# AdaLN block: gated linear attention, latent causal attention, and top-1 expert MLP

A Trainium2 kernel in Tile, and a series of changes to it. Each change is traced through the code, then its result is given.

The kernel loads its constants and weights once, computes the modulation vectors in a setup pool, and then walks `B // 2` steps of two sequences, 512 tokens per step. Each step has three generators, `gla`, `attention` and `moe`, whose pieces are sorted by start time into `order`, so that parts of neighbouring steps interleave. The matmuls of the steps write PSUM through two pools of four banks, `ps_sc` and `ps_ge`; VectorE and ScalarE evacuate them, GpSimd takes SBUF-only elementwise work, and DMAs are issued from the sync, scalar and gpsimd queues. In `attention` the negated row maxima are split into two bf16 parts, turned by a transpose and added to the transposed scores by a matmul with `sel`, so that `AF.Exp` reads score minus maximum. The tracked reads and writes of each tile, and the slots of each tag, order all engines.

## The inputs

The reference program's inputs, by name, type and shape:

~~~text
L0_attn_x: float32 [32, 256, 128]
L0_attn_Wq: float32 [128, 128]
L0_attn_Wk: float32 [128, 128]
L0_attn_Wv: float32 [128, 256]
L0_attn_Wg: float32 [128, 256]
L0_attn_gk_w1: float32 [128, 16]
L0_attn_gk_w2: float32 [16, 128]
L0_attn_gk_b2: float32 [128]
L0_attn_g_norm_w: float32 [64]
L0_attn_Wo: float32 [256, 128]
L0_ffn_norm1_w: float32 [128]
L0_ffn_norm2_w: float32 [128]
L0_ffn_Wq: float32 [128, 128]
L0_ffn_Wdkv: float32 [64, 128]
L0_ffn_Wuk: float32 [128, 64]
L0_ffn_Wuv: float32 [128, 64]
L0_ffn_Wo: float32 [128, 128]
L0_ffn_ln_g: float32 [64]
L0_ffn_ln_b: float32 [64]
L0_ffn_gate_w: float32 [4, 128]
L0_ffn_gate_b: float32 [4]
L0_ffn_W1: float32 [4, 512, 128]
L0_ffn_b1: float32 [4, 512]
L0_ffn_W2: float32 [4, 128, 512]
L0_ffn_b2: float32 [4, 128]
L0_c: float32 [32, 128]
L0_wmod: float32 [128, 768]
~~~

## The kernel

This version passes the check below.

~~~python
from contextlib import ExitStack
import concourse.bass as bass
import concourse.tile as tile
from concourse import mybir
from concourse._compat import with_exitstack
F32 = mybir.dt.float32
BF16 = mybir.dt.bfloat16
AF = mybir.ActivationFunctionType
ALU = mybir.AluOpType
AX = mybir.AxisListType
PSUM = bass.MemoryType.PSUM
P = 128
L = 256
GH, GDK, GDV = 4, 32, 64
CH = 64
AH, AD = 16, 8
NE, FF = 4, 512
FC = FF // P
LAT = 64
NEG = -(2.0 ** 120)
T = 2 * L
NT = T // P
N_PARTS = {"gla": 17, "attention": 24, "moe": 21}
def bc(ap, at, n):
    out = ap.unsqueeze(at)
    shape = list(out.shape)
    shape[at] = n
    return out.to_broadcast(shape)
@with_exitstack
def adaln_block(ctx: ExitStack, tc: tile.TileContext, d, out):
    nc = tc.nc
    x_d = d["x"]
    B = x_d.shape[0]
    NSTEP = B // 2
    const = ctx.enter_context(tc.tile_pool(name="const", bufs=1))
    dram = ctx.enter_context(tc.tile_pool(name="dram", bufs=1, space=bass.MemoryType.DRAM))
    nc.scalar.preload_act_table_set("natural_log_exp_and_others")
    def load(name, shape, eng):
        t = const.tile(list(shape), F32, tag="w_" + name, name="w_" + name)
        eng.dma_start(t, d[name])
        return t
    cs = const.tile([P, 1412], F32, name="w_consts")
    nc.sync.dma_start(cs[:, 0:896], d["consts"][:, 0:896])
    nc.sync.dma_start(cs[:, 896:1412], d["consts"][:, 1408:1924])
    ident = cs[:, 0:128]
    lu16 = cs[:, 128:256]
    su16 = cs[:, 256:384]
    cmask = cs[:, 384:512]
    bd = cs[:, 512:768]
    tri = cs[:, 768:896]
    cos, sin = cs[:, 896:1152], cs[:, 1152:1408]
    jm = cs[:, 1408:1412]
    cols = load("cols", [P, 21], nc.scalar)
    gnw, n1w, n2w = cols[:, 0:1], cols[:, 1:2], cols[:, 2:3]
    lng, lnb = cols[0:LAT, 3:4], cols[0:LAT, 4:5]
    b1 = cols[:, 5:21]
    gkb = load("gkb", [1, P], nc.scalar)
    a_wg = load("a_wg", [P, L], nc.scalar)
    a_wkv = load("a_wkv", [P, P + L], nc.scalar)
    a_wq = load("a_wq", [P, P], nc.scalar)
    a_wo = load("a_wo", [P, 2, P], nc.scalar)
    f_wq = load("f_wq", [P, 2, P], nc.scalar)
    f_wd = load("f_wd", [P, LAT], nc.scalar)
    f_wk = load("f_wk", [LAT, 2, P], nc.scalar)
    f_wv = load("f_wv", [LAT, P], nc.scalar)
    f_wo = const.tile([P, 2, P], F32, name="f_wo")
    nc.gpsimd.memset(f_wo, 0.0)
    for g in range(4):
        for i in range(2):
            r, hd = 32 * g + (AD + 1) * (1 - i), 4 * g + i
            for h in range(2):
                nc.scalar.dma_start(
                    f_wo[r : r + AD, h, :], d["f_wo"][(hd + 2 * h) * AD : (hd + 2 * h + 1) * AD, :]
                )
    gw = load("gw", [P, NE], nc.scalar)
    b2 = load("b2", [NE, P], nc.scalar)
    gbb = const.tile([P, NE], F32, name="gbb")
    nc.scalar.dma_start(gbb, d["gb"].partition_broadcast(P))
    eps5 = const.tile([P, 1], F32, name="eps5")
    nc.gpsimd.memset(eps5, 1e-5)
    eps6 = const.tile([P, 1], F32, name="eps6")
    nc.gpsimd.memset(eps6, 1e-6)
    one = const.tile([P, 1], F32, name="one")
    nc.gpsimd.memset(one, 1.0)
    ones_row = const.tile([1, P], F32, name="ones_row")
    nc.gpsimd.memset(ones_row, 1.0)
    pri = const.tile([P, NE], F32, name="pri")
    for e in range(NE):
        nc.gpsimd.memset(pri[:, e : e + 1], float(NE - e))
    identb = const.tile([P, P], BF16, name="identb")
    nc.vector.tensor_copy(identb, ident)
    mask = const.tile([P, P], BF16, name="mask")
    nc.vector.tensor_copy(mask, tri)
    maskT = const.tile([P, P], BF16, name="maskT")
    nc.gpsimd.memset(maskT, 0.0)
    nc.gpsimd.affine_select(maskT, maskT, [[1, P]], ALU.is_ge, NEG, base=0, channel_multiplier=-1)
    selc = const.tile([P, 4], F32, name="selc")
    nc.vector.tensor_reduce(
        selc, ident.rearrange("p (g x j) -> p j g x", g=4, j=4)[:, :, :, 0:2], AX.XY, ALU.add
    )
    sel = const.tile([P, 4, P], BF16, name="sel")
    nc.vector.tensor_copy(sel, bc(selc, 2, P))
    nmx = [const.tile([P, 2, 4, 32], BF16, name=f"nmx{b}") for b in range(2)]
    for t in nmx:
        nc.gpsimd.memset(t, 0.0)
    vm = const.tile([P, NT, AH, 32], F32, name="vm")
    nc.gpsimd.memset(vm, 0.0)
    vm_pairs = vm.rearrange("p n (h i) c -> p (n h) (i c)", i=2)
    nc.gpsimd.memset(vm_pairs[:, :, 2 * AD + 1 : 2 * AD + 2], 1.0)
    nc.gpsimd.memset(vm_pairs[:, :, 32 + AD : 32 + AD + 1], 1.0)
    vm_values = vm_pairs[:, :, AD + 1 : AD + 47].rearrange("p n (i c) -> p n i c", c=23)
    vm_values = vm_values[:, :, :, 0:AD]
    def log_sigmoid(ls, z):
        nc.scalar.activation(ls, z, AF.Abs)
        nc.scalar.activation(ls, ls, AF.Exp, scale=-1.0)
        nc.scalar.activation(ls, ls, AF.Ln, bias=one)
        nc.vector.scalar_tensor_tensor(ls, z, 0.0, ls, ALU.min, ALU.subtract)
    saT = const.tile([P, B], F32, name="saT")
    caT = const.tile([P, B], F32, name="caT")
    w12 = const.tile([P, P], F32, name="w12")
    mod_d = dram.tile([B, 4 * P], F32, name="mod_d")
    with tc.tile_pool(name="setup", bufs=1) as setup, tc.tile_pool(
        name="setup_ps", bufs=1, space=PSUM
    ) as setup_ps:
        def temp(name, shape):
            return setup.tile(list(shape), F32, tag=name, name=name)
        cT, wmod = temp("cT", [P, B]), temp("wmod", [P, 6 * P])
        gk1T, gk2 = temp("gk1T", [16, P]), temp("gk2", [16, P])
        for t, n in ((cT, "cT"), (wmod, "wmod"), (gk1T, "gk1T"), (gk2, "gk2")):
            nc.gpsimd.dma_start(t, d[n])
        w12_ps = setup_ps.tile([P, P], F32, name="w12_ps")
        nc.tensor.matmul(w12_ps, lhsT=gk1T, rhs=gk2, start=True, stop=True)
        nc.vector.tensor_copy(w12, w12_ps)
        csl = temp("csl", [P, B])
        log_sigmoid(csl, cT)
        nc.scalar.activation(csl, csl, AF.Exp)
        scT = temp("scT", [P, B])
        nc.vector.tensor_mul(scT, cT, csl)
        modT_ps = setup_ps.tile([P, 2 * B], F32, name="modT_ps")
        for j in range(2):
            nc.tensor.matmul(
                modT_ps[:, j * B : (j + 1) * B], lhsT=wmod[:, j * P : (j + 1) * P], rhs=scT,
                start=True, stop=True,
            )
        nc.vector.tensor_copy(saT, modT_ps[:, 0:B])
        nc.vector.tensor_scalar(caT, modT_ps[:, B : 2 * B], 1.0, None, ALU.add)
        mod_ps = setup_ps.tile([B, 4 * P], F32, name="mod_ps")
        nc.tensor.matmul(mod_ps, lhsT=scT, rhs=wmod[:, 2 * P : 6 * P], start=True, stop=True)
        mrow = temp("mrow", [B, 4, P])
        for j in (0, 3):
            m = mod_ps[:, j * P : (j + 1) * P]
            mag = temp(f"mag{j}", [B, P])
            nc.scalar.activation(mag, m, AF.Abs)
            sg = temp(f"sg{j}", [B, P])
            nc.vector.tensor_scalar(sg, m, 0.0, 2.0, ALU.is_ge, ALU.mult)
            nc.vector.tensor_scalar(sg, sg, -1.0, None, ALU.add)
            nc.vector.scalar_tensor_tensor(mrow[:, j, :], mag, 0.25, sg, ALU.max, ALU.mult)
        nc.vector.tensor_copy(mrow[:, 1, :], mod_ps[:, P : 2 * P])
        nc.vector.tensor_scalar(mrow[:, 2, :], mod_ps[:, 2 * P : 3 * P], 1.0, None, ALU.add)
        nc.sync.dma_start(mod_d, mrow.rearrange("b k f -> b (k f)"))
    w1 = load("w1", [P, NE, FF], nc.scalar)
    w2 = load("w2", [P, NE, FC, P], nc.scalar)
    io = ctx.enter_context(tc.tile_pool(name="io", bufs=2))
    wk = ctx.enter_context(tc.tile_pool(name="wk", bufs=1))
    pp = ctx.enter_context(tc.tile_pool(name="pp", bufs=5))
    hp = ctx.enter_context(tc.tile_pool(name="hp", bufs=8))
    st = ctx.enter_context(tc.tile_pool(name="st", bufs=4))
    ps_sc = ctx.enter_context(tc.tile_pool(name="ps_sc", bufs=4, space=PSUM))
    ps_ge = ctx.enter_context(tc.tile_pool(name="ps_ge", bufs=4, space=PSUM))
    def ps(name):
        return ps_ge.tile([P, 512], F32, tag="ps", name=name)
    def sc(name):
        return ps_sc.tile([P, 512], F32, tag="sc", name=name)
    def rsqrt(v, n, eps, scale, name):
        r = st.tile([P, n], F32, tag=f"r{n}", name=name)
        nc.scalar.activation(r, v, AF.Ln, bias=eps, scale=scale)
        nc.scalar.activation(r, r, AF.Exp, scale=-0.5)
        return r
    def normalise(dst, src, name):
        s6 = st.tile([P, NT, 6], F32, tag="s6", name=f"s6{name}")
        mv = st.tile([P, NT, 2], F32, tag="mv", name=f"mv{name}")
        for i in range(NT):
            nc.vector.bn_stats(s6[:, i, :], src[:, i, :])
        for i in range(NT):
            nc.vector.bn_aggr(mv[:, i, :], s6[:, i, :])
        r = rsqrt(mv[:, :, 1], NT, eps5, 1.0, f"rs{name}")
        for i in range(NT):
            nc.vector.tensor_scalar(
                dst[:, i, :], src[:, i, :], mv[:, i, 0:1], r[:, i : i + 1], ALU.subtract, ALU.mult
            )
    def rms_normalise(dst, src, name):
        sq = wk.tile([P, NT, P], F32, tag="sq", name=f"sq{name}", bufs=2)
        nc.scalar.activation(sq, src, AF.Square)
        ss = st.tile([P, NT], F32, tag="ss", name=f"ss{name}")
        nc.vector.tensor_reduce(ss, sq, AX.X, ALU.add)
        r = rsqrt(ss, NT, eps6, 1.0 / P, f"rr{name}")
        for i in range(NT):
            nc.vector.tensor_scalar(dst[:, i, :], src[:, i, :], r[:, i : i + 1], None, ALU.mult)
    def transposed(src, name, width=P):
        pt = ps(f"tp{name}")
        for i in range(NT):
            nc.tensor.transpose(pt[0:width, i * P : (i + 1) * P], src[:, i, :], ident)
        return pt
    state = {}
    def fetch(s):
        xt = io.tile([P, NT, P], F32, tag="x", name=f"x{s}")
        nc.sync.dma_start(
            xt.rearrange("p (b i) f -> p b i f", b=2),
            x_d[2 * s : 2 * s + 2].rearrange("b (i p) f -> p b i f", p=P),
        )
        state[s] = {"x": xt}
    def fetch_mod(s, name, k, n):
        mod = io.tile([P, 2, n, P], F32, tag=f"mod_{name}", name=f"mod_{name}{s}")
        nc.sync.dma_start(
            mod.rearrange("p b k f -> p b (k f)"),
            mod_d[2 * s : 2 * s + 2, k * P : (k + n) * P].partition_broadcast(P),
        )
        return mod
    def gla(s):
        xt = state[s]["x"]
        ga = fetch_mod(s, "a", 0, 1)
        xh = wk.tile([P, NT, P], F32, tag="xn", name=f"xh{s}", bufs=2)
        normalise(xh, xt, f"a{s}")
        yield
        pt = transposed(xh, f"a{s}")
        hT = wk.tile([P, T], F32, tag="hT", name=f"hT{s}")
        for b in range(2):
            g = 2 * s + b
            nc.vector.tensor_scalar(
                hT[:, b * L : (b + 1) * L], pt[:, b * L : (b + 1) * L],
                caT[:, g : g + 1], saT[:, g : g + 1], ALU.mult, ALU.add,
            )
        yield
        z = ps(f"z{s}")
        nc.tensor.matmul(z, lhsT=ones_row, rhs=bc(gkb, 1, NT), start=True, stop=False)
        for i in range(NT):
            nc.tensor.matmul(
                z[:, i * P : (i + 1) * P], lhsT=hT[:, i * P : (i + 1) * P], rhs=w12,
                start=False, stop=(i == NT - 1),
            )
        ls = wk.tile([P, 512], F32, tag="ls", name=f"ls{s}")
        log_sigmoid(ls, z)
        yield
        sig = wk.tile([P, 2, 512], F32, tag="sig", name=f"sig{s}")
        for b in range(2):
            g_ps = ps(f"g{s}_{b}")
            for i in range(2):
                t0 = b * L + i * P
                nc.tensor.matmul(
                    g_ps[:, i * L : (i + 1) * L], lhsT=hT[:, t0 : t0 + P], rhs=a_wg,
                    start=True, stop=True,
                )
            log_sigmoid(sig[:, b, :], g_ps)
            nc.scalar.activation(sig[:, b, :], sig[:, b, :], AF.Exp)
            nc.vector.tensor_mul(sig[:, b, :], g_ps, sig[:, b, :])
            yield
        kv = wk.tile([P, NT, P + L], F32, tag="kv", name=f"kv{s}")
        for i in range(NT):
            kv_ps = ps(f"kv{s}_{i}")
            nc.tensor.matmul(
                kv_ps[:, 0 : P + L], lhsT=hT[:, i * P : (i + 1) * P], rhs=a_wkv,
                start=True, stop=True,
            )
            nc.scalar.copy(kv[:, i, :], kv_ps[:, 0 : P + L])
            if i % 2:
                yield
        rev = ps(f"rev{s}")
        nc.tensor.matmul(rev, lhsT=su16, rhs=ls, start=True, stop=True)
        bT = ps(f"bT{s}")
        for i in range(NT):
            nc.tensor.matmul(
                bT[:, i * P : (i + 1) * P], lhsT=ls[:, i * P : (i + 1) * P], rhs=lu16,
                start=True, stop=True,
            )
        kh = wk.tile([P, NT, P], F32, tag="kh", name=f"kh{s}")
        nc.scalar.activation(kh.rearrange("p i f -> p (i f)"), rev, AF.Exp)
        nc.gpsimd.tensor_mul(kh, kv[:, :, 0:P], kh)
        eb = wk.tile([P, T], F32, tag="eb", name=f"eb{s}")
        nc.scalar.activation(eb, bT, AF.Exp)
        kg = wk.tile([P, T], F32, tag="kg", name=f"kg{s}")
        nc.scalar.activation(kg, bT, AF.Exp, scale=-1.0)
        yield
        qT = ps(f"qT{s}")
        nc.tensor.matmul(qT, lhsT=a_wq, rhs=hT, start=True, stop=True)
        kT = ps(f"kT{s}")
        nc.tensor.matmul(kT, lhsT=a_wkv[:, 0:P], rhs=hT, start=True, stop=True)
        qg = wk.tile([P, T], F32, tag="qg", name=f"qg{s}")
        nc.vector.scalar_tensor_tensor(qg, qT, GDK ** -0.5, eb, ALU.mult, ALU.mult)
        nc.vector.tensor_mul(kg, kT, kg)
        yield
        hst = wk.tile([P, 3, 2, L], F32, tag="hst", name=f"hst{s}")
        for c in range(3):
            r0 = (c % 2) * CH
            u = ps(f"u{s}_{c}")
            for b in range(2):
                i = 2 * b + c // 2
                nc.tensor.matmul(
                    u[:, b * L : (b + 1) * L], lhsT=kh[r0 : r0 + CH, i, :],
                    rhs=kv[r0 : r0 + CH, i, P : P + L], start=True, stop=True,
                )
            if c == 0:
                nc.scalar.copy(hst[:, 0].rearrange("p b f -> p (b f)"), u)
            else:
                for b in range(2):
                    last = b * L + c * CH + CH - 1
                    nc.vector.scalar_tensor_tensor(
                        hst[:, c, b, :], hst[:, c - 1, b, :], eb[:, last : last + 1],
                        u[:, b * L : (b + 1) * L], ALU.mult, ALU.add,
                    )
            nc.gpsimd.tensor_mul(hst[:, c], hst[:, c], bc(bd, 1, 2))
        yield
        am = wk.tile([P, GH, NT, P], F32, tag="am", name=f"am{s}")
        a_ps = [sc(f"a{s}_{h}") for h in range(GH)]
        for i in range(NT):
            for h in range(GH):
                nc.tensor.matmul(
                    a_ps[h][:, i * P : (i + 1) * P],
                    lhsT=kg[h * GDK : (h + 1) * GDK, i * P : (i + 1) * P],
                    rhs=qg[h * GDK : (h + 1) * GDK, i * P : (i + 1) * P],
                    start=True, stop=True,
                )
        for h in range(GH):
            nc.vector.tensor_mul(
                am[:, h], a_ps[h].rearrange("p (i t) -> p i t", i=NT), bc(cmask, 1, NT)
            )
        yield
        ss = st.tile([P, 16], F32, tag="oss", name=f"oss{s}")
        op = []
        for b in range(2):
            o = ps(f"o{s}_{b}")
            for i in range(2):
                n = 2 * b + i
                for h in range(GH):
                    nc.tensor.matmul(
                        o[:, i * L + h * GDV : i * L + (h + 1) * GDV],
                        lhsT=am[:, h, n, :], rhs=kv[:, n, P + h * GDV : P + (h + 1) * GDV],
                        start=(i == 0 and h == 0), stop=False,
                    )
                for c in range(2 * i, 2 * i + 2):
                    if c == 0:
                        continue
                    r0 = (c % 2) * CH
                    nc.tensor.matmul(
                        o[r0 : r0 + CH, i * L : (i + 1) * L],
                        lhsT=qg[:, b * L + c * CH : b * L + (c + 1) * CH], rhs=hst[:, c - 1, b, :],
                        start=False, stop=(i == 1),
                    )
            osq = wk.tile([P, 512], F32, tag="sq", name=f"osq{s}_{b}", bufs=2)
            nc.scalar.activation(osq, o, AF.Square)
            nc.vector.tensor_reduce(
                ss[:, b * 8 : (b + 1) * 8], osq.rearrange("p (g e) -> p g e", e=GDV), AX.X, ALU.add
            )
            op.append(o)
            yield
        r = rsqrt(ss, 16, eps5, 1.0 / GDV, f"ro{s}")
        osb = wk.tile([P, 2, 512], F32, tag="osb", name=f"osb{s}")
        for b in range(2):
            nc.vector.tensor_mul(
                osb[:, b].rearrange("p (g e) -> p g e", e=GDV),
                op[b].rearrange("p (g e) -> p g e", e=GDV),
                bc(r[:, b * 8 : (b + 1) * 8], 2, GDV),
            )
            nc.gpsimd.tensor_mul(osb[:, b], osb[:, b], sig[:, b])
        yield
        oT = wk.tile([P, 2, 2, L], F32, tag="oT", name=f"oT{s}")
        for b in range(2):
            t_ps = ps(f"ot{s}_{b}")
            for c in range(2):
                for i in range(2):
                    nc.tensor.transpose(
                        t_ps[:, c * L + i * P : c * L + (i + 1) * P],
                        osb[:, b, i * L + c * P : i * L + (c + 1) * P], ident,
                    )
            nc.scalar.activation(oT[:, b].rearrange("p c t -> p (c t)"), t_ps, AF.Copy, scale=gnw)
            yield
        w_ps = ps(f"wo{s}")
        for b in range(2):
            for i in range(2):
                for c in range(2):
                    n = 2 * b + i
                    nc.tensor.matmul(
                        w_ps[:, n * P : (n + 1) * P], lhsT=oT[:, b, c, i * P : (i + 1) * P],
                        rhs=a_wo[:, c, :], start=(c == 0), stop=(c == 1),
                    )
        x1 = wk.tile([P, NT, P], F32, tag="x1", name=f"x1{s}", bufs=3)
        for b in range(2):
            nc.vector.tensor_mul(
                x1[:, 2 * b : 2 * b + 2, :],
                w_ps[:, b * L : (b + 1) * L].rearrange("p (i f) -> p i f", i=2),
                bc(ga[:, b, 0, :], 1, 2),
            )
        nc.gpsimd.tensor_add(x1, x1, xt)
        state[s]["x1"] = x1
    def attention(s):
        x1 = state[s]["x1"]
        mod = fetch_mod(s, "b", 1, 2)
        h2 = wk.tile([P, NT, P], F32, tag="h2", name=f"h2{s}")
        normalise(h2, x1, f"b{s}")
        h2v = h2.rearrange("p (b i) f -> p b i f", b=2)
        nc.gpsimd.tensor_mul(h2v, h2v, bc(mod[:, :, 1, :], 2, 2))
        nc.gpsimd.tensor_add(h2v, h2v, bc(mod[:, :, 0, :], 2, 2))
        yield
        xn = wk.tile([P, NT, P], F32, tag="xn", name=f"xn{s}", bufs=2)
        rms_normalise(xn, h2, f"b{s}")
        yield
        pt = transposed(xn, f"b{s}")
        xnT = wk.tile([P, T], F32, tag="xnT", name=f"xnT{s}")
        nc.scalar.activation(xnT, pt, AF.Copy, scale=n1w)
        yield
        def rotary(w, rhs, name, dst):
            parts = []
            for j, tab in enumerate((cos, sin)):
                r_ps = ps(f"{name}{j}")
                nc.tensor.matmul(r_ps, lhsT=w[:, j, :], rhs=rhs, start=True, stop=True)
                t = wk.tile([P, 2, L], F32, tag=f"rot{j}", name=f"rot{name}{j}")
                nc.vector.tensor_mul(t, r_ps.rearrange("p (b t) -> p b t", b=2), bc(tab, 1, 2))
                parts.append(t.rearrange("p b t -> p (b t)"))
            nc.gpsimd.tensor_add(dst, parts[0], parts[1])
        l_ps = ps(f"lat{s}")
        for i in range(NT):
            nc.tensor.matmul(
                l_ps[:, i * LAT : (i + 1) * LAT], lhsT=xnT[:, i * P : (i + 1) * P], rhs=f_wd,
                start=True, stop=True,
            )
        lat = wk.tile([P, NT, LAT], F32, tag="lat", name=f"latn{s}")
        normalise(lat, l_ps[:, 0 : NT * LAT].rearrange("p (i f) -> p i f", i=NT), f"l{s}")
        yield
        qT = wk.tile([P, T], F32, tag="aqT", name=f"aqT{s}")
        rotary(f_wq, xnT, f"q{s}_", qT)
        qm = wk.tile([P, 4, T], F32, tag="qm", name=f"qm{s}")
        for j in range(4):
            nc.vector.tensor_scalar(qm[:, j, :], qT, jm[:, j : j + 1], None, ALU.mult)
        yield
        pt = transposed(lat, f"l{s}", LAT)
        latT = wk.tile([LAT, T], F32, tag="latT", name=f"latT{s}")
        nc.vector.tensor_scalar(latT, pt[0:LAT, :], lng, lnb, ALU.mult, ALU.add)
        yield
        kT = wk.tile([P, T], F32, tag="akT", name=f"akT{s}")
        rotary(f_wk, latT, f"k{s}_", kT)
        km = wk.tile([P, 4, T], F32, tag="km", name=f"km{s}")
        for j in range(4):
            nc.vector.tensor_scalar(km[:, j, :], kT, jm[:, j : j + 1], None, ALU.mult)
        v_ps = ps(f"v{s}")
        for i in range(NT):
            nc.tensor.matmul(
                v_ps[:, i * P : (i + 1) * P], lhsT=latT[:, i * P : (i + 1) * P], rhs=f_wv,
                start=True, stop=True,
            )
        nc.scalar.copy(vm_values, v_ps.rearrange("p (n i e) -> p n i e", i=2, e=AD))
        attT = wk.tile([P, 2, T], F32, tag="attT", name=f"attT{s}")
        yield
        def masked_scores(b, qb, j0, per):
            n_k, t0 = qb + 1, b * L
            banks = [sc(f"s{s}_{b}{qb}{j0}_{g}") for g in range(4)]
            for g in range(4):
                last = banks[g].rearrange("p (a c k) -> p a c k", a=per, c=n_k)[:, :, qb, :]
                nc.tensor.matmul(
                    last, lhsT=identb, rhs=bc(mask, 1, per), start=True, stop=False,
                    skip_group_check=True,
                )
            for g in range(4):
                nc.tensor.matmul(
                    banks[g],
                    lhsT=qT[g * 32 : g * 32 + 32, t0 + qb * P : t0 + (qb + 1) * P],
                    rhs=km[g * 32 : g * 32 + 32, j0 : j0 + per, t0 : t0 + n_k * P],
                    start=False, stop=True, skip_group_check=True,
                )
            for g in range(4):
                nc.vector.tensor_reduce(
                    nm[b][:, qb, g, j0 : j0 + per], banks[g].rearrange("p (a k) -> p a k", a=per),
                    AX.X, ALU.max, negate=True,
                )
        def turned_maxima(b):
            nx = nmx[b]
            nc.vector.tensor_copy(nx[:, :, :, 0:4], nm[b])
            nc.vector.tensor_tensor(nx[:, :, :, 4:8], nm[b], nx[:, :, :, 0:4], ALU.subtract)
            t_ps = ps_ge.tile([P, 1024], BF16, tag="ps", name=f"nt{s}_{b}")
            for qb in range(2):
                nc.tensor.transpose(
                    t_ps[:, qb * P : (qb + 1) * P], nx[:, qb].rearrange("p g r -> p (g r)"), identb
                )
            nmT = wk.tile([P, L], BF16, tag="nmT", name=f"nmT{s}_{b}", bufs=2)
            nc.vector.tensor_copy(nmT, t_ps[:, 0:L])
            return nmT
        def probabilities(b, nmT, kb, j0):
            per, q0 = (2, 0) if kb == 0 else (4, P)
            t0, nq = b * L, L - q0
            banks = [sc(f"t{s}_{b}{kb}{j0}_{g}") for g in range(4)]
            for g in range(4):
                first = banks[g].rearrange("p (a q) -> p a q", a=per)[:, :, 0:P]
                nc.tensor.matmul(
                    first, lhsT=identb, rhs=bc(maskT, 1, per), start=True, stop=False,
                    skip_group_check=True,
                )
            for j in range(per):
                for g in range(4):
                    r = slice(g * 32, g * 32 + 8)
                    nc.tensor.matmul(
                        banks[g][:, j * nq : (j + 1) * nq], lhsT=sel[r, j0 + j, :],
                        rhs=nmT[r, q0:L], start=False, stop=False, skip_group_check=True,
                    )
            for g in range(4):
                r = slice(g * 32, g * 32 + 32)
                nc.tensor.matmul(
                    banks[g], lhsT=kT[r, t0 + kb * P : t0 + (kb + 1) * P],
                    rhs=qm[r, j0 : j0 + per, t0 + q0 : t0 + L],
                    start=False, stop=True, skip_group_check=True,
                )
            out = []
            for g in range(4):
                pT = pp.tile([P, 512], F32, tag="pT", name=f"pT{s}_{b}{kb}{j0}_{g}", bufs=12)
                nc.scalar.activation(pT, banks[g], AF.Exp, scale=AD ** -0.5)
                out.append(pT)
            return out
        def values(b, h, o, pair, later):
            for kb in range(2):
                for i in range(2):
                    for g in range(4):
                        hd = 4 * g + 2 * h + i
                        if kb == 0:
                            rhs, q0 = pair[g][:, i * L : (i + 1) * L], 0
                        else:
                            rhs, q0 = later[g][:, (2 * h + i) * P : (2 * h + i + 1) * P], P
                        nc.tensor.matmul(
                            o[32 * g : 32 * g + 32, h * L + q0 : (h + 1) * L],
                            lhsT=vm[:, 2 * b + kb, hd, :], rhs=rhs,
                            start=(h == 0 and kb == 0 and i == 0),
                            stop=(h == 1 and kb == 1 and i == 1), skip_group_check=True,
                        )
        def divided(b, o):
            sums = wk.tile([P, 512], F32, tag="sums", name=f"sums{s}_{b}")
            nc.vector.stream_shuffle(sums, o, [8] * 9 + [17] * 9 + [8] * 14)
            nc.vector.reciprocal(sums, sums)
            nc.vector.tensor_mul(
                attT[:, :, b * L : (b + 1) * L], o.rearrange("p (h q) -> p h q", h=2),
                sums.rearrange("p (h q) -> p h q", h=2),
            )
        nm = [
            st.tile([P, 2, 4, 4], F32, tag=f"nm{b}", name=f"nm{s}_{b}", bufs=2) for b in range(2)
        ]
        sets = [(0, 0, 4), (1, 0, 2), (1, 2, 2)]
        for x in sets:
            masked_scores(0, *x)
            yield
        nmT = turned_maxima(0)
        masked_scores(1, *sets[0])
        yield
        later = probabilities(0, nmT, 1, 0)
        yield
        masked_scores(1, *sets[1])
        yield
        pair = probabilities(0, nmT, 0, 0)
        yield
        masked_scores(1, *sets[2])
        yield
        nmT1 = turned_maxima(1)
        pair1 = probabilities(0, nmT, 0, 2)
        yield
        o = ps(f"ao{s}_0")
        values(0, 0, o, pair, later)
        yield
        later1 = probabilities(1, nmT1, 1, 0)
        yield
        values(0, 1, o, pair1, later)
        divided(0, o)
        yield
        pair = probabilities(1, nmT1, 0, 0)
        yield
        pair1 = probabilities(1, nmT1, 0, 2)
        yield
        o = ps(f"ao{s}_1")
        values(1, 0, o, pair, later1)
        yield
        values(1, 1, o, pair1, later1)
        divided(1, o)
        yield
        w_ps = ps(f"fo{s}")
        for i in range(NT):
            for h in range(2):
                nc.tensor.matmul(
                    w_ps[:, i * P : (i + 1) * P], lhsT=attT[:, h, i * P : (i + 1) * P],
                    rhs=f_wo[:, h, :], start=(h == 0), stop=(h == 1),
                )
        x3 = wk.tile([P, NT, P], F32, tag="x3", name=f"x3{s}", bufs=2)
        nc.vector.tensor_add(x3, w_ps.rearrange("p (i f) -> p i f", i=NT), h2)
        state[s]["x3"] = x3
    def moe(s):
        x1, x3 = (state[s][k] for k in ("x1", "x3"))
        gb = fetch_mod(s, "g", 3, 1)
        xn = wk.tile([P, NT, P], F32, tag="xn", name=f"xm{s}", bufs=2)
        rms_normalise(xn, x3, f"d{s}")
        yield
        pt = transposed(xn, f"d{s}")
        xT = wk.tile([P, T], F32, tag="xmT", name=f"xmT{s}")
        nc.scalar.activation(xT, pt, AF.Copy, scale=n2w)
        yield
        g_ps = ps(f"gate{s}")
        for i in range(NT):
            nc.tensor.matmul(
                g_ps[:, i * NE : (i + 1) * NE], lhsT=xT[:, i * P : (i + 1) * P], rhs=gw,
                start=True, stop=True,
            )
        lg = st.tile([P, NT, NE], F32, tag="lg", name=f"lg{s}")
        nc.vector.tensor_add(
            lg, g_ps[:, 0 : NT * NE].rearrange("p (i e) -> p i e", i=NT), bc(gbb, 1, NT)
        )
        mx = st.tile([P, NT], F32, tag="mx", name=f"mx{s}")
        nc.vector.tensor_reduce(mx, lg, AX.X, ALU.max)
        nc.vector.tensor_tensor(lg, lg, bc(mx, 2, NE), ALU.is_equal)
        nc.vector.tensor_mul(lg, lg, bc(pri, 1, NT))
        nc.vector.tensor_reduce(mx, lg, AX.X, ALU.max)
        oh = st.tile([P, NT, NE], F32, tag="oh", name=f"oh{s}")
        nc.vector.tensor_tensor(oh, lg, bc(mx, 2, NE), ALU.is_equal)
        acc = wk.tile([P, NT, P], F32, tag="acc", name=f"acc{s}")
        yield
        hidden = {}
        for e in range(NE + 1):
            if e < NE:
                hidden[e] = []
                for c in range(FC):
                    n = e * FC + c
                    h_ps = ps(f"h{s}_{n}")
                    nc.tensor.matmul(
                        h_ps, lhsT=w1[:, e, c * P : (c + 1) * P], rhs=xT, start=True, stop=True
                    )
                    ht = hp.tile([P, T], F32, tag="ht", name=f"ht{s}_{n}")
                    if n % 2:
                        nc.scalar.activation(ht, h_ps, AF.Relu, bias=b1[:, n : n + 1])
                    else:
                        nc.vector.tensor_scalar(
                            ht, h_ps, b1[:, n : n + 1], 0.0, ALU.add, ALU.max
                        )
                    hidden[e].append(ht)
                    if c % 2:
                        yield
            if e == 0:
                pt = transposed(oh, f"e{s}", NE)
                ohT = wk.tile([NE, T], F32, tag="ohT", name=f"ohT{s}")
                nc.vector.tensor_copy(ohT, pt[0:NE, :])
                yield
                b_ps = ps(f"b2{s}")
                for i in range(NT):
                    nc.tensor.matmul(
                        b_ps[:, i * P : (i + 1) * P], lhsT=ohT[:, i * P : (i + 1) * P], rhs=b2,
                        start=True, stop=True,
                    )
                nc.vector.tensor_add(acc, b_ps.rearrange("p (i f) -> p i f", i=NT), x3)
                continue
            hts = hidden.pop(e - 1)
            y = ps(f"y{s}_{e}")
            for i in range(NT):
                for c in range(FC):
                    nc.tensor.matmul(
                        y[:, i * P : (i + 1) * P], lhsT=hts[c][:, i * P : (i + 1) * P],
                        rhs=w2[:, e - 1, c, :], start=(c == 0), stop=(c == FC - 1),
                    )
                if i % 2:
                    yield
            for i in range(NT):
                nc.vector.scalar_tensor_tensor(
                    acc[:, i, :], y[:, i * P : (i + 1) * P], oh[:, i, e - 1 : e], acc[:, i, :],
                    ALU.mult, ALU.add,
                )
        accv = acc.rearrange("p (b i) f -> p b i f", b=2)
        nc.gpsimd.tensor_mul(accv, accv, bc(gb[:, :, 0, :], 2, 2))
        res = io.tile([P, NT, P], F32, tag="res", name=f"res{s}")
        nc.gpsimd.tensor_add(res, acc, x1)
        nc.sync.dma_start(
            out[2 * s : 2 * s + 2].rearrange("b (i p) f -> p b i f", p=P),
            res.rearrange("p (b i) f -> p b i f", b=2),
        )
        del state[s]
    order = []
    for s in range(NSTEP):
        order.append((s - 2.0, fetch, s, None))
        for part, start in ((gla, s - 1.3), (attention, float(s)), (moe, s + 1.35)):
            n, run = N_PARTS[part.__name__], part(s)
            order += [(start + i / n, part, s, run) for i in range(n)]
    order.sort(key=lambda x: x[0])
    for _, part, s, run in order:
        if run is None:
            part(s)
        else:
            next(run, None)
def _constants():
    import numpy as np
    a = np.arange(P)
    same = (a[:, None] // CH) == (a[None, :] // CH)
    upto = same & (a[:, None] <= a[None, :])
    after = same & (a[:, None] > a[None, :])
    bd = (a[:, None] // GDK) == (np.arange(L)[None, :] // GDV)
    tri = np.where(a[None, :] <= a[:, None], 0.0, NEG)
    half = AD // 2
    freq = (1.0 / np.float32(10000.0) ** (np.arange(half, dtype=np.float32) / np.float32(half)))
    ang = np.arange(L, dtype=np.float32)[None, :] * freq.astype(np.float32)[a % half][:, None]
    cos, sin = np.cos(ang.astype(np.float64)), np.sin(ang.astype(np.float64))
    sin = np.where((a % AD < half)[:, None], -sin, sin)
    sc = AD ** -0.5
    jm = (a[:, None] // AD) % 4 == np.arange(4)[None, :]
    parts = [np.eye(P), upto / 16.0, after / 16.0, upto, bd, tri, cos * sc, sin * sc, cos, sin, jm]
    return np.ascontiguousarray(np.concatenate(parts, axis=1).astype(np.float32))
def kernel(**inputs):
    import numpy as np
    import concourse.bacc as bacc
    from concourse.bass_utils import run_bass_kernel_spmd as run
    w = {k[3:]: np.asarray(v) for k, v in inputs.items()}
    swap = np.arange(P).reshape(AH, 2, AD // 2)[:, ::-1].reshape(P)
    def col(v):
        c = np.zeros((P, 1), v.dtype)
        c[: v.size, 0] = v
        return c
    wq, wk = w["ffn_Wq"], w["ffn_Wuk"]
    arrays = {
        "x": w["attn_x"],
        "cT": w["c"].T,
        "wmod": w["wmod"],
        "consts": _constants(),
        "cols": np.concatenate(
            [
                col(np.concatenate([w["attn_g_norm_w"]] * 2)), col(w["ffn_norm1_w"]),
                col(w["ffn_norm2_w"]), col(w["ffn_ln_g"]), col(w["ffn_ln_b"]),
                w["ffn_b1"].reshape(NE * FF // P, P).T,
            ],
            axis=1,
        ),
        "a_wq": w["attn_Wq"],
        "a_wkv": np.concatenate([w["attn_Wk"], w["attn_Wv"]], axis=1),
        "a_wg": w["attn_Wg"],
        "gk1T": w["attn_gk_w1"].T,
        "gk2": w["attn_gk_w2"],
        "gkb": w["attn_gk_b2"][None, :],
        "a_wo": w["attn_Wo"].reshape(2, P, P).transpose(1, 0, 2),
        "f_wq": np.stack([wq.T, wq[swap].T], axis=1),
        "f_wd": w["ffn_Wdkv"].T,
        "f_wk": np.stack([wk.T, wk[swap].T], axis=1),
        "f_wv": w["ffn_Wuv"].T,
        "f_wo": w["ffn_Wo"].T,
        "gw": w["ffn_gate_w"].T,
        "gb": w["ffn_gate_b"],
        "b2": w["ffn_b2"],
        "w1": w["ffn_W1"].transpose(2, 0, 1),
        "w2": w["ffn_W2"].reshape(NE, P, FF // P, P).transpose(3, 0, 2, 1),
    }
    arrays = {f"in_{k}": np.ascontiguousarray(v) for k, v in arrays.items()}
    nc = bacc.Bacc("TRN2", target_bir_lowering=False, num_devices=1)
    aps = {
        k[3:]: nc.dram_tensor(k, v.shape, mybir.dt.from_np(v.dtype), kind="ExternalInput").ap()
        for k, v in arrays.items()
    }
    shape = w["attn_x"].shape
    out = nc.dram_tensor("out_0", shape, F32, kind="ExternalOutput").ap()
    with tile.TileContext(nc) as tc:
        adaln_block(tc, aps, out)
    r = run(nc, [arrays], core_ids=[0])
    return r.results[0]["out_0"]
~~~

## The check

Each version is built for the chip and then run in the instruction-level simulator with its race detector on. The run must end, and the outputs must be finite and agree with the reference within bounds. A version can fail by a data race (a PSUM bank conflict among them), a semaphore race, a deadlock, NaN or inf, wrong values, a read of memory that it has not written, or a refusal by the build. The simulator fills memory that was never written with NaN and refuses most reads of bytes that still belong to an earlier tile. Tile gives a tile its slot at its first write; tiles of one tag take their slots in the order in which the code first writes them, while other ready work may be reordered; a deadlock over slots is found when the kernel is built.

## Change 1, to the kernel above

This one passes the check and is taken as given; some later changes start from it.

~~~diff
--- before.py
+++ after.py
@@ -710,6 +710,10 @@
         c[: v.size, 0] = v
         return c
     wq, wk = w["ffn_Wq"], w["ffn_Wuk"]
+    padded_wo = np.zeros((P, 2, P), w["ffn_Wo"].dtype)
+    for hd in range(AH):
+        r = 32 * (hd // 4) + (AD + 1) * (1 - hd % 2)
+        padded_wo[r : r + AD, hd % 4 // 2] = w["ffn_Wo"].T[hd * AD : (hd + 1) * AD]
     arrays = {
         "x": w["attn_x"],
         "cT": w["c"].T,
~~~

## Change 2, on top of change 1

~~~diff
--- before.py
+++ after.py
@@ -63,15 +63,7 @@
     f_wd = load("f_wd", [P, LAT], nc.scalar)
     f_wk = load("f_wk", [LAT, 2, P], nc.scalar)
     f_wv = load("f_wv", [LAT, P], nc.scalar)
-    f_wo = const.tile([P, 2, P], F32, name="f_wo")
-    nc.gpsimd.memset(f_wo, 0.0)
-    for g in range(4):
-        for i in range(2):
-            r, hd = 32 * g + (AD + 1) * (1 - i), 4 * g + i
-            for h in range(2):
-                nc.scalar.dma_start(
-                    f_wo[r : r + AD, h, :], d["f_wo"][(hd + 2 * h) * AD : (hd + 2 * h + 1) * AD, :]
-                )
+    f_wo = load("f_wo", [P, 2, P], nc.scalar)
     gw = load("gw", [P, NE], nc.scalar)
     b2 = load("b2", [NE, P], nc.scalar)
     gbb = const.tile([P, NE], F32, name="gbb")
@@ -738,7 +730,7 @@
         "f_wd": w["ffn_Wdkv"].T,
         "f_wk": np.stack([wk.T, wk[swap].T], axis=1),
         "f_wv": w["ffn_Wuv"].T,
-        "f_wo": w["ffn_Wo"].T,
+        "f_wo": padded_wo,
         "gw": w["ffn_gate_w"].T,
         "gb": w["ffn_gate_b"],
         "b2": w["ffn_b2"],
~~~

The zeroing and the per-head DMAs of `f_wo` are replaced by one load of the array `padded_wo`, which the host now passes as `f_wo`. Two things are to be checked: whether `padded_wo` puts each head at the partitions and half where `values` leaves that head in `attT`, and whether its remaining rows are zero wherever `attT` holds anything other than head values.

`values` sends head `hd = 4 * g + 2 * h + i` to partitions `32 * g : 32 * g + 32` and column half `h`. In `vm`, an even head (`i` = 0) keeps its values in columns 9 to 16 and a one in column 17; an odd head keeps values in 0 to 7 and a one in 8. `divided` copies this layout into `attT[:, h]`. The host writes `padded_wo[r : r + AD, hd % 4 // 2]` with `r = 32 * (hd // 4) + (AD + 1) * (1 - hd % 2)`: offset 9 for even heads, 0 for odd, and half `h`. Head placement agrees, the largest row is 112, and the array's shape [128, 2, 128] is the one that `load` names.

In each group of 32, rows 8 and 17 of `o` hold the two sums and rows 18 to 31 hold zero. The shuffle list gives row 8 itself, row 17 itself, and rows 18 to 31 the sum in row 8. After the reciprocal these rows of `attT` are 1, 1 and 0, all finite. `np.zeros` left their weight rows at zero, so they add nothing to `w_ps`.

Verdict: it passes the check.

Result: the version passed the check.

## Change 3, on top of change 1

~~~diff
--- before.py
+++ after.py
@@ -39,9 +39,7 @@
         t = const.tile(list(shape), F32, tag="w_" + name, name="w_" + name)
         eng.dma_start(t, d[name])
         return t
-    cs = const.tile([P, 1412], F32, name="w_consts")
-    nc.sync.dma_start(cs[:, 0:896], d["consts"][:, 0:896])
-    nc.sync.dma_start(cs[:, 896:1412], d["consts"][:, 1408:1924])
+    cs = load("consts", [P, 1544], nc.sync)
     ident = cs[:, 0:128]
     lu16 = cs[:, 128:256]
     su16 = cs[:, 256:384]
@@ -50,6 +48,8 @@
     tri = cs[:, 768:896]
     cos, sin = cs[:, 896:1152], cs[:, 1152:1408]
     jm = cs[:, 1408:1412]
+    triT = cs[:, 1412:1540]
+    selc = cs[:, 1540:1544]
     cols = load("cols", [P, 21], nc.scalar)
     gnw, n1w, n2w = cols[:, 0:1], cols[:, 1:2], cols[:, 2:3]
     lng, lnb = cols[0:LAT, 3:4], cols[0:LAT, 4:5]
@@ -695,9 +695,11 @@
     ang = np.arange(L, dtype=np.float32)[None, :] * freq.astype(np.float32)[a % half][:, None]
     cos, sin = np.cos(ang.astype(np.float64)), np.sin(ang.astype(np.float64))
     sin = np.where((a % AD < half)[:, None], -sin, sin)
-    sc = AD ** -0.5
+    triT = tri.T
+    sel = (a[:, None] % 4 == np.arange(4)[None, :]) & (a[:, None] % 32 < 8)
     jm = (a[:, None] // AD) % 4 == np.arange(4)[None, :]
-    parts = [np.eye(P), upto / 16.0, after / 16.0, upto, bd, tri, cos * sc, sin * sc, cos, sin, jm]
+    parts = [np.eye(P), upto / 16.0, after / 16.0, upto, bd, tri, cos, sin, jm,
+             triT, sel]
     return np.ascontiguousarray(np.concatenate(parts, axis=1).astype(np.float32))
 def kernel(**inputs):
     import numpy as np
~~~

The scaled cosine and sine tables leave `consts`, the columns `triT` and `selc` join it, and one load fills `cs`, while the on-chip construction of `maskT` and `selc` remains. Two things are to be checked: whether each slice of `cs` matches the new order and widths of `parts`, and whether `sel` is built from correct values given that `selc` is bound twice.

The entries of `parts` now have widths 128, 128, 128, 128, 256, 128, 256, 256, 4, 128 and 4, which add up to the 1544 columns of the load. `ident`, `lu16`, `su16`, `cmask`, `bd` and `tri` keep their places below 896. `cos` lies at 896:1152, `sin` at 1152:1408, `jm` at 1408:1412, `triT` at 1412:1540 and the selector at 1540:1544, exactly the bounds of the slices. The tables read by `rotary` are unscaled, as in the version it starts from, and `AF.Exp` still applies `scale=AD ** -0.5` once.

`selc` is first a view of `cs[:, 1540:1544]`. Further down, `selc = const.tile([P, 4], F32, name="selc")` rebinds the name, `nc.vector.tensor_reduce` writes that tile, and only then does `nc.vector.tensor_copy(sel, bc(selc, 2, P))` read it. The reduction adds `ident` columns 32g + 4x + j for x of 0 and 1, so entry (p, j) is 1 where p % 32 < 8 and p % 4 = j. The tile is fully written before its read, and `maskT` is still produced by its `memset` and `affine_select`.

Verdict: it passes the check.

Result: the version passed the check.

## Change 4, on top of change 3

~~~diff
--- before.py
+++ after.py
@@ -63,15 +63,7 @@
     f_wd = load("f_wd", [P, LAT], nc.scalar)
     f_wk = load("f_wk", [LAT, 2, P], nc.scalar)
     f_wv = load("f_wv", [LAT, P], nc.scalar)
-    f_wo = const.tile([P, 2, P], F32, name="f_wo")
-    nc.gpsimd.memset(f_wo, 0.0)
-    for g in range(4):
-        for i in range(2):
-            r, hd = 32 * g + (AD + 1) * (1 - i), 4 * g + i
-            for h in range(2):
-                nc.scalar.dma_start(
-                    f_wo[r : r + AD, h, :], d["f_wo"][(hd + 2 * h) * AD : (hd + 2 * h + 1) * AD, :]
-                )
+    f_wo = load("f_wo", [P, 2, P], nc.scalar)
     gw = load("gw", [P, NE], nc.scalar)
     b2 = load("b2", [NE, P], nc.scalar)
     gbb = const.tile([P, NE], F32, name="gbb")
@@ -92,12 +84,7 @@
     mask = const.tile([P, P], BF16, name="mask")
     nc.vector.tensor_copy(mask, tri)
     maskT = const.tile([P, P], BF16, name="maskT")
-    nc.gpsimd.memset(maskT, 0.0)
-    nc.gpsimd.affine_select(maskT, maskT, [[1, P]], ALU.is_ge, NEG, base=0, channel_multiplier=-1)
-    selc = const.tile([P, 4], F32, name="selc")
-    nc.vector.tensor_reduce(
-        selc, ident.rearrange("p (g x j) -> p j g x", g=4, j=4)[:, :, :, 0:2], AX.XY, ALU.add
-    )
+    nc.vector.tensor_copy(maskT, triT)
     sel = const.tile([P, 4, P], BF16, name="sel")
     nc.vector.tensor_copy(sel, bc(selc, 2, P))
     nmx = [const.tile([P, 2, 4, 32], BF16, name=f"nmx{b}") for b in range(2)]
@@ -509,7 +496,7 @@
             out = []
             for g in range(4):
                 pT = pp.tile([P, 512], F32, tag="pT", name=f"pT{s}_{b}{kb}{j0}_{g}", bufs=12)
-                nc.scalar.activation(pT, banks[g], AF.Exp, scale=AD ** -0.5)
+                nc.scalar.activation(pT, banks[g], AF.Exp)
                 out.append(pT)
             return out
         def values(b, h, o, pair, later):
@@ -740,7 +727,7 @@
         "f_wd": w["ffn_Wdkv"].T,
         "f_wk": np.stack([wk.T, wk[swap].T], axis=1),
         "f_wv": w["ffn_Wuv"].T,
-        "f_wo": w["ffn_Wo"].T,
+        "f_wo": padded_wo,
         "gw": w["ffn_gate_w"].T,
         "gb": w["ffn_gate_b"],
         "b2": w["ffn_b2"],
~~~

`f_wo` is loaded whole from `padded_wo`, `maskT` and `selc` are taken from `consts`, and the `Exp` in `probabilities` loses its `scale` argument. Two things are to be checked: whether `triT` and `selc` equal the values formerly built on chip, and whether the factor `AD ** -0.5` is applied exactly once between `rotary` and `pT`.

`triT` is `tri.T`, 0 where the row index is at most the column index and `NEG` elsewhere, which is what `affine_select` kept for j - p of at least 0. The host selector is 1 where p % 32 < 8 and p % 4 = j, the entries that the reduction over `ident` produced. The slices 1412:1540 and 1540:1544 reach them, so this place holds.

`rotary` multiplies by `cos` and `sin` at `cs` columns 896:1408. In `parts` these are plain `cos, sin`; the host passes `wq.T` and `wk.T` unscaled, and `jm` is 0 or 1. `banks[g]` therefore holds the raw score minus its raw maximum. The Trainium skill's ScalarE page says that an ACTIVATE computes `func(scale * in + bias)`, and `nc.scalar.activation(pT, banks[g], AF.Exp)` now passes no scale.

The factor 8 ** -0.5 = 0.354 is thus applied zero times. A key 2 below the maximum weighs exp(-2) = 0.135 where 0.493 is due. `divided` normalises by sums of the same `pT`, which does not restore the ratios, so `attT`, `x3` and the output hold finite but wrong values.

Verdict: it gives wrong values.

Result: the version gave wrong values.

~~~text
output 0 (32, 256, 128): relative error 1.694e-01 (under 2e-2 is asked for); farthest at (30, 81, 110): -1.5705699920654297 for -0.009415507316589355
~~~

## Change 5, on top of change 3

~~~diff
--- before.py
+++ after.py
@@ -63,15 +63,7 @@
     f_wd = load("f_wd", [P, LAT], nc.scalar)
     f_wk = load("f_wk", [LAT, 2, P], nc.scalar)
     f_wv = load("f_wv", [LAT, P], nc.scalar)
-    f_wo = const.tile([P, 2, P], F32, name="f_wo")
-    nc.gpsimd.memset(f_wo, 0.0)
-    for g in range(4):
-        for i in range(2):
-            r, hd = 32 * g + (AD + 1) * (1 - i), 4 * g + i
-            for h in range(2):
-                nc.scalar.dma_start(
-                    f_wo[r : r + AD, h, :], d["f_wo"][(hd + 2 * h) * AD : (hd + 2 * h + 1) * AD, :]
-                )
+    f_wo = load("f_wo", [P, 2, P], nc.scalar)
     gw = load("gw", [P, NE], nc.scalar)
     b2 = load("b2", [NE, P], nc.scalar)
     gbb = const.tile([P, NE], F32, name="gbb")
@@ -740,7 +732,7 @@
         "f_wd": w["ffn_Wdkv"].T,
         "f_wk": np.stack([wk.T, wk[swap].T], axis=1),
         "f_wv": w["ffn_Wuv"].T,
-        "f_wo": w["ffn_Wo"].T,
+        "f_wo": padded_wo,
         "gw": w["ffn_gate_w"].T,
         "gb": w["ffn_gate_b"],
         "b2": w["ffn_b2"],
~~~

The memset and the per-head DMAs that filled `f_wo` give way to one load, and the host passes `padded_wo` under that name. Two things are to be checked: whether the shape and head placement of `padded_wo` equal those of the tile the DMAs built, and whether the rows of `attT` outside the heads meet zero weights and are finite.

The loops being removed wrote head `hd + 2 * h`, with `hd` = 4g + i, to `f_wo[r : r + AD, h, :]` at r = 32g + 9(1 - i). For head H the host loop uses `32 * (hd // 4)`, which is 32g, `(AD + 1) * (1 - hd % 2)`, which is 9(1 - i), and `hd % 4 // 2`, which is h. The source rows `w["ffn_Wo"].T[hd * AD : (hd + 1) * AD]` are the same 8 rows of 128 values. Shape [128, 2, 128] matches `load("f_wo", [P, 2, P], nc.scalar)`, and the 16 heads fill 16 separate blocks.

Heads occupy offsets 0 to 7 and 9 to 16 in each group of 32 partitions, so offsets 8, 17 and 18 to 31 stay at the zeros of `np.zeros`. In `o`, 8 and 17 receive the sums from the ones in `vm`, and 18 to 31 receive zeros. `stream_shuffle` hands each of them a sum of exponentials, in which the key at the row maximum gives about 1, so the reciprocal is finite. `attT` holds 1, 1 and 0 there, and zero weights remove them.

Verdict: it passes the check.

Result: the version passed the check.
